# A change to a kernel

A Trainium2 kernel in raw Bass. Each change is traced through the code before it is run; then its result is given, and at the end why.

## The inputs

From the reference program:

~~~python
kernel_name = 'mk_adaln_attn_ffn_d1_seqx_r4_c9ca4f'
~~~

The reference program's inputs, by name, type and shape:

~~~text
x: float32 [4, 512, 512]
fside_BxSxS_0: float32 [4, 512, 512]
cond_512: float32 [4, 128]
L0_cond_w: float32 [512]
L0_cond_u: float32 [512]
L0_attn_ln1_g: float32 [512]
L0_attn_ln1_b: float32 [512]
L0_attn_ln2_g: float32 [512]
L0_attn_ln2_b: float32 [512]
L0_attn_tm_w: float32 [512]
L0_attn_tm_u: float32 [512]
L0_attn_tm_mu_r: float32 [512]
L0_attn_tm_mu_k: float32 [512]
L0_attn_tm_mu_v: float32 [512]
L0_attn_tm_Wr: float32 [512, 512]
L0_attn_tm_Wk: float32 [512, 512]
L0_attn_tm_Wv: float32 [512, 512]
L0_attn_tm_Wout: float32 [512, 512]
L0_attn_cm_mu_r: float32 [512]
L0_attn_cm_mu_k: float32 [512]
L0_attn_cm_Wr: float32 [512, 512]
L0_attn_cm_Wk: float32 [512, 512]
L0_attn_cm_Wv: float32 [512, 512]
L0_cond2_w: float32 [512]
L0_cond2_u: float32 [512]
L0_ffn_gate_w: float32 [32, 512]
L0_ffn_gate_bias: float32 [32]
L0_ffn_fc1_w: float32 [256, 512]
L0_ffn_fc2_w: float32 [512, 256]
L0_ffn_w1: float32 [32, 256, 256]
L0_ffn_w2: float32 [32, 256, 256]
L0_ffn_shared_up_w: float32 [1024, 512]
L0_ffn_shared_down_w: float32 [512, 1024]
~~~

## The kernel

This version passes the check below. Parts that the changes do not touch are left out, as marked.

~~~python
import math
from contextlib import ExitStack
import concourse.bass as bass
from concourse import mybir
F32 = mybir.dt.float32
ALU = mybir.AluOpType
ACT = mybir.ActivationFunctionType
AX = mybir.AxisListType
P = 128
VECTORS = ['cond_w', 'cond2_w', 'cond_u', 'cond2_u', 'tm_u', 'ln1_g', 'ln1_b', 'ln2_g', 'ln2_b',
           'mu_r', 'mu_k', 'mu_v', 'cm_mu_r', 'cm_mu_k']
SQUARES = ['Wr', 'Wk', 'Wv', 'Wout', 'cWr', 'cWk', 'cWv']
# ... lines 13 to 17 left out
class Steps:
    def __init__(self, eng, sem):
        self.eng, self.sem, self.base, self.n = eng, sem, 0, 0
    def did(self, instruction):
        instruction.then_inc(self.sem, 1)
        self.n += 1
    def wait(self):
        self.eng.wait_ge(self.sem, self.base + self.n)
    def rebase(self, base):
        self.base, self.n = base, 0
def build(nc, A):
    B, C, T = A['xT'].shape
    K = C // P
    E = A['gateT'].shape[1]
    LAT = A['fc1T'].shape[1]
# ... lines 33 to 35 left out
    SH = A['upT'].shape[1]
    KS = SH // P
    TT = T // P
    NT = B * TT
# ... lines 40 to 44 left out
    q2_dram = nc.dram_tensor("q2_scratch", [B, C, T], F32).ap()
    slots_in = nc.dram_tensor("slots_in", [SLOT_BLOCKS, P, LAT], F32).ap()
    slots_out = nc.dram_tensor("slots_out", [SLOT_BLOCKS, P, LAT], F32).ap()
    xs_dram = nc.dram_tensor("xs_scratch", [B, C, T], F32).ap()
    ctx = ExitStack()
    with ctx:
# ... lines 51 to 54 left out
        def place(*dims):
            n = math.prod(dims)
            at = top[0]
            top[0] += (n + 7) // 8 * 8
            assert top[0] <= limit, (top[0], limit)
            v = arena[:, at:at + n]
            if len(dims) == 1:
                return v
            names = 'abcd'[:len(dims)]
            return v.rearrange(f"p ({' '.join(names)}) -> p {' '.join(names)}",
                               **{c: d for c, d in zip(names, dims)})
        def sem(name):
            return ctx.enter_context(nc.semaphore(name))
        ones = place(P)
# ... lines 69 to 71 left out
        out_scale = small[:, 4:8]
# ... lines 73 to 86 left out
        MR, MK, MV = (place(K, T) for _ in range(3))
        NR, NK = (place(K, T) for _ in range(2))
# ... lines 89 to 99 stand in the diff
        EU, EUV = (place(2, T) for _ in range(2))
        F = place(2, 2, T)
        INV = place(T)
        Q2 = place(2, T)
        ZROW = NR[:, 0, 0:LAT]
# ... lines 105 to 109 left out
        def bank(n):
            return psum[:, n, :]
        S = {n: sem(n) for n in '''
            params_loaded ones_ready cond_summed cond_ready coeffs_ready
            keys_clipped keys_exp ev_ready euv_ready fwd_done bwd_done den_ready num_ready inv_ready scaled_by_inv fin_done
            gates_ready
            q2_stored0 q2_stored1 k_loaded0 k_loaded1
            xa_loaded0 xa_loaded1 sigx_ready y_ready y_tile
            z1_ready sq1_ready mean1_done var1_done rs1_ready norm1_ready h1_ready mix1_ready
            z2_ready sq2_ready mean2_done var2_done rs2_ready norm2_ready h2_ready mix2_ready
            r_mm k_mm v_mm o_mm r2_mm k2_mm v2_mm
            r_evac k_evac v_evac o_evac r2_evac k2_evac k2_ready v2_evac
            xf_loaded qf_loaded0 qf_loaded1 xnew_ready xnew_sig xs_ready xs_stored0 xs_stored1
            dve_step act_step sp_settled
            up_loaded down_loaded fg_loaded bias_loaded fg_mm logits_copied rows_copied sig_ready
            selected ranked routed ident_ready slots_zeroed0 slots_zeroed1 zero_ready scattered
            up_mm up_relu up_ready down_mm down_evac w1_loaded w2_loaded
            xg_loaded0 xg_loaded1 xg_loaded2 xg_loaded3 y_stored0 y_stored1 y_stored2 y_stored3
# ... lines 128 to 130 left out
        w_loaded = {n: sem("loaded_" + n) for n in SQUARES}
        xs_in = [sem(f"xs_in{b}") for b in range(B)]
        gathered = [sem(f"gathered{q}") for q in range(4)]
        def item(i, half, b, k, w, par):
            return dict(i=i, half=half, b=b, k=k, w=w, par=par, prev=None)
        first_items = [item(k, k // 2, 0, k, 0, k % 2) for k in range(K)]
        ORDER = [(1, 0)] + [(0, k) for k in range(K)] + [(1, k) for k in range(1, K)]
        def body_items(b):
            return [item(K + 8 * b + j, 2 + 4 * b + j // 2, b if w else b + 1, k, w, j % 2) for j, (w, k) in enumerate(ORDER)]
        def last_items(b):
            return [item(K + 8 * b + k, 2 + 4 * b + k // 2, b, k, 1, k % 2) for k in range(K)]
        def view(dram, b):
            return dram[b].rearrange("(k p) t -> p k t", p=P)
# ... lines 144 to 148 left out
        XS = place(B, K, T)
        UPW = place(K, SH)
# ... lines 151 to 157 left out
        FG = place(K, LAT + E)
        BIAS = place(E)
        SC = place(NT, E)
        assert top[0] <= region2 + K * T
        SB, SEL, EQ, PRE, RM, CW = (place(NT, E) for _ in range(6))
# ... lines 163 to 176 left out
        STRICT = place(P)
# ... lines 178 to 199 left out
        after = top[0]
        top[0] = end2
        XGB = place(4, 2, LAT)
        YO = place(4, 2, LAT)
# ... lines 204 to 208 left out
        def ld(sp, dst, name):
            return sp.dma_start(dst, A[name].rearrange("(k p) d -> p k d", p=P))
        def load_shared(sp):
            ld(sp, UPW, 'upT').then_inc(S['up_loaded'], 16)
            ld(sp, DOWNW, 'downT').then_inc(S['down_loaded'], 16)
        def pair(dram, i):
            return dram[bass.ds(2 * i, 2)].rearrange("c p d -> p c d")
        def xg_load(sp, i, q, h):
            if not (isinstance(i, int) and i < 4):
                sp.wait_ge(S['t1_mm'], i - 3)
                sp.sem_inc(S['sp_settled'], 1)
            sp.dma_start(XGB[:, q], pair(slots_in, i)).then_inc(S[f'xg_loaded{q}'], 16)
        def y_store(sp, i, q, h):
# ... lines 222 to 242 stand in the diff
            quarter = E // 4
            def load_w1(n):
# ... lines 245 to 269 left out
            ld(sp, UPW, 'upT').then_inc(S['up_loaded'], 16)
            for b in range(2, B):
                sp.dma_start(XS[:, b], view(xs_dram, b)).then_inc(xs_in[b], 16)
            ld(sp, DOWNW, 'downT').then_inc(S['down_loaded'], 16)
            ld(sp, FC2, 'fc2T').then_inc(S['fc2_loaded'], 16)
            for b in range(B):
                for m in range(K):
                    sp.wait_ge(S['out_ready'], 4 * b + m + 1)
                    sp.dma_start(view(A['out'], b)[:, m, :], XN[:, b, m]).then_inc(S['out_stored0'], 16)
            sp.wait_ge(S['out_stored0'], 16 * B * K)
        def part3_pool(pool):
            pool.wait_ge(S['xs_stored0'], 16 * 2 * B)
            pool.wait_ge(S['xs_stored1'], 16 * 2 * B)
            pool.wait_ge(S['v2_mm'], 4 * B)
            pool.memset(IDENT, 0.0)
            pool.memset(STRICT, 1.0).then_inc(S['ident_ready'], 1)
            pool.wait_ge(S['ident_ready'], 1)
# ... lines 287 to 291 left out
            pool.iota(ICOL, pattern=[[1, NB]], base=0, channel_multiplier=0,
                      allow_small_or_imprecise_dtypes=True).then_inc(S['ident_ready'], 1)
            pool.wait_ge(S['routed'], 1)
            pool.wait_ge(S['rows_copied'], NT)
# ... lines 296 to 299 left out
            for n in range(NT):
                for j in range(TOPK):
                    pool.indirect_dma_start(rows_in, bass.IndirectOffsetOnAxis(ap=POSU[:, n, j:j + 1], axis=0),
# ... lines 303 to 306 left out
            for n in range(NT):
                if n >= 4:
                    pool.wait_ge(S['combined'], n - 3)
                for j in range(TOPK):
# ... lines 311 to 327 stand in the diff
                    ins = pe.matmul(bank(FG_BANK[n])[:, 0:LAT + E], XS[:, b, k, tt * P:(tt + 1) * P], FG[:, k],
                                    start=(k == 0), stop=(k == K - 1))
                ins.then_inc(S['fg_mm'], 1)
        def logits(act, tiles):
            for n in tiles:
                act.wait_ge(S['fg_mm'], n + 1)
                act.activation(SC[:, n], bank(FG_BANK[n])[:, LAT:LAT + E], ACT.Copy).then_inc(S['logits_copied'], 1)
        def rows(dve, tiles):
            for n in tiles:
                dve.wait_ge(S['logits_copied'], n + 1)
                dve.tensor_copy(XLR[:, n], bank(FG_BANK[n])[:, 0:LAT]).then_inc(S['rows_copied'], 1)
        def part2_pe(pe):
            def product(out, w, x, m, kt):
# ... lines 341 to 354 stand in the diff
                    n = K * b + m
# ... lines 356 to 367 stand in the diff
                                       max_val=E - 1, skip_runtime_bounds_check_because="the routing caps it")
                        for c in range(2)]
            def t1(i, q, h):
                pe.wait_ge(S[f'xg_loaded{q}'], 16 * h + 16)
                if not (isinstance(i, int) and i < 2):
# ... lines 373 to 378 left out
            def m1(i, q, h, e):
                pe.wait_ge(S['xT_copied'], i + 1)
                if not (isinstance(i, int) and i < 2):
                    pe.wait_ge(S['h_relu'], i - 1)
                for c in range(2):
                    for k in range(KL):
                        ins = pe.matmul(bank(2 + q % 2)[:, c * INTER:(c + 1) * INTER], XTB[:, q % 2, c, k],
                                        W1[:, bass.ds(e[c], 1), k].rearrange("p o i -> p (o i)"),
# ... lines 387 to 433 left out
            def latent(b):
# ... lines 435 to 443 left out
                for m in range(K):
# ... lines 445 to 447 left out
                    product(bank(7), FC2, [YL[:, k] for k in range(KL)], m, KL).then_inc(S['fc2_mm'], 1)
            pe.wait_ge(S['y_copied'], NP)
            shared(2)
            pe.wait_ge(S['fc2_loaded'], 16)
            latent(0)
            shared(3)
# ... lines 454 to 460 stand in the diff
            act.activation(SC, SC, ACT.Sigmoid).then_inc(S['sig_ready'], 1)
            def shared(b):
                for m in range(KS):
                    n = KS * b + m
                    act.wait_ge(S['up_mm'], n + 1)
                    if m == 0 and b:
                        act.wait_ge(S['down_mm'], K * b)
                    act.activation(HS[:, m], bank(n % 3), ACT.Relu).then_inc(S['up_relu'], 1)
                    if m % 2:
                        act.wait_ge(S['up_relu'], n + 1)
                        act.activation(HS[:, m - 1:m + 1], HS[:, m - 1:m + 1], ACT.Square).then_inc(S['up_ready'], 1)
            shared(0)
            shared(1)
            def relu(i, q, h):
                act.wait_ge(S['m1_mm'], i + 1)
                if not (isinstance(i, int) and i < 2):
# ... lines 477 to 508 left out
            shared(2)
            shared(3)
        def part2_dve(dve, step):
# ... lines 512 to 518 stand in the diff
            dve.memset(RM, 1.0)
            dve.memset(MANY, 1.0)
# ... lines 521 to 526 left out
            dve.wait_ge(S['bias_loaded'], 16)
            bias = BIAS.rearrange("p (o e) -> p o e", o=1).to_broadcast([P, NT, E])
            did(dve.tensor_tensor(SB, SC, bias, ALU.add))
# ... lines 530 to 551 left out
            dve.tensor_tensor(SEL, SB, eighth, ALU.is_gt)
            did(dve.tensor_tensor(EQ, SB, eighth, ALU.is_equal))
            dve.tensor_reduce(CNT, SEL, AX.X, ALU.add)
# ... lines 555 to 560 left out
            ins = dve.tensor_tensor(SEL, SEL, EQ, ALU.add)
            ins.then_inc(S['selected'], 1)
            dve.wait_ge(S['selected'], 1)
            did(dve.tensor_tensor(CW, SEL, SC, ALU.mult))
            did(dve.tensor_reduce(TOT, CW, AX.X, ALU.add))
# ... lines 566 to 572 stand in the diff
            total = INC[:, :, NT - 1:NT].to_broadcast([P, E, NT])
            ramp = JCOL.rearrange("p (o j) -> p o j", o=1).to_broadcast([P, E, NT])
            dve.wait_ge(S['ident_ready'], 2)
# ... lines 576 to 583 left out
            did(dve.tensor_tensor(SB, SB, SEL, ALU.mult))
            for n in range(NT):
# ... lines 586 to 591 stand in the diff
            did(dve.tensor_tensor(EQ3, EQ3, CW.rearrange("p n (o e) -> p n o e", o=1).to_broadcast([P, NT, TOPK, E]), ALU.mult))
            did(dve.tensor_reduce(W8, EQ3, AX.X, ALU.add))
# ... lines 594 to 597 left out
            down(dve, 1)
            def xT(i, q, h):
                dve.wait_ge(S['t1_mm'], i + 1)
                if not (isinstance(i, int) and i < 2):
# ... lines 602 to 660 left out
        def down(dve, b):
            for m in range(K):
                down_tile(dve, b, m)
        block = ctx.enter_context(nc.Block())
        @block.sync
        def _(sp):
            sp.dma_start(vec, A['vectors'].rearrange("p (v k) -> p v k", k=K)).then_inc(S['params_loaded'], 16)
            sp.dma_start(condT, A['condT']).then_inc(S['params_loaded'], 16)
            def settle():
                sp.sem_inc(S['sp_settled'], 1)
            def load_key(it):
# ... lines 672 to 675 left out
                sp.dma_start(KV[:, par], view(A['fT'], it['b'])[:, it['k'], :]).then_inc(S[f'k_loaded{par}'], 16)
            def store_q2(it):
# ... lines 678 to 680 left out
                sp.dma_start(view(q2_dram, it['b'])[:, it['k'], :], Q2[:, ring]).then_inc(S[f'q2_stored{ring}'], 16)
            def load_x(b, k):
                if not (isinstance(b, int) and b == 0 and k < 2):
                    sp.wait_ge(S['y_tile'], 4 * b + k - 1)
                settle()
                sp.dma_start(XA[:, k % 2], view(A['xT'], b)[:, k, :]).then_inc(S[f'xa_loaded{k % 2}'], 16)
            def load_x_again(b):
                if not (isinstance(b, int) and b == 0):
                    sp.wait_ge(S['xnew_ready'], 4 * b)
                    settle()
                sp.dma_start(XF, view(A['xT'], b)).then_inc(S['xf_loaded'], 16)
            def load_final(b, m):
                if m == 0:
# ... lines 694 to 711 stand in the diff
                if z == 0:
                    sp.wait_ge(S['zero_ready'], 1)
                sp.dma_start(slots_in[z * per:(z + 1) * per].rearrange("i p d -> p i d"),
                             ZROW.rearrange("p (o d) -> p o d", o=1).to_broadcast([P, per, LAT]))\
                  .then_inc(S[f'slots_zeroed{z % 2}'], 16)
            def iteration(b, prev, nxt, before):
                items = body_items(b) if nxt else last_items(b)
                for n, it in enumerate(items):
                    if n + 1 < len(items):
                        load_key(items[n + 1])
                    elif nxt:
                        load_key(last_items(b + 1)[0])
                    earlier = items[n - 1] if n else before
                    if earlier is not None and earlier['w'] == 1:
                        store_q2(earlier)
                    if not prev:
# ... lines 728 to 734 left out
                    if prev and n == (5 if nxt else 1):
                        load_x_again(b - 1)
                        load_final(b - 1, 0)
# ... lines 738 to 743 stand in the diff
                load_key(it)
            for n in SQUARES[:3]:
                sp.dma_start(W[n], A[n].rearrange("(k p) d -> p k d", p=P)).then_inc(w_loaded[n], 16)
            for it in first_items[2:]:
                load_key(it)
            load_key(body_items(0)[0])
            load_x(0, 0)
            load_x(0, 1)
            for n in SQUARES[3:]:
                sp.dma_start(W[n], A[n].rearrange("(k p) d -> p k d", p=P)).then_inc(w_loaded[n], 16)
            load_x(0, 2)
            load_x(0, 3)
            iteration(0, False, True, None)
            with sp.Fori(1, B - 1) as b:
# ... lines 758 to 766 stand in the diff
        def _(pool):
            def mid(it):
                i, par = it['i'], it['par']
                pool.wait_ge(S['keys_exp'], i + 1)
                if not (isinstance(i, int) and i < 2):
# ... lines 772 to 783 left out
            def gate_product(b, m):
                pool.wait_ge(S['k_evac'], 4 * b + m + 1)
# ... lines 786 to 806 stand in the diff
            step = Steps(act, S['act_step'])
            act.wait_ge(S['params_loaded'], 32)
# ... lines 809 to 826 left out
            def slot(it, nx):
                if nx is not None:
                    pre(nx)
                post(it)
            def gates(b, m):
                act.wait_ge(S['gates_ready'], 4 * b + m)
                act.wait_ge(S['r_mm'], 4 * b + m + 1)
                act.activation(SRt, bank(RKV[m % 2][0]), ACT.Sigmoid).then_inc(S['r_evac'], 1)
                act.wait_ge(S['k_mm'], 4 * b + m + 1)
                act.activation(SKt, bank(RKV[m % 2][1]), ACT.Sigmoid, bias=tmu[:, m:m + 1]).then_inc(S['k_evac'], 1)
            def square(which, b):
                act.wait_ge(S[f'z{which}_ready'], b + 1)
                if which == 2:
                    for q in range(2):
                        act.wait_ge(S[f'slots_zeroed{q}'], 16 * ZEROS // 2)
                dst = MR if which == 1 else NR
                act.activation(dst, H[:, :, 1:T + 1], ACT.Square).then_inc(S[f'sq{which}_ready'], 1)
            def rsqrt(which, b):
                act.wait_ge(S[f'var{which}_done'], b + 1)
                step.did(act.activation(RS, bank(6), ACT.Ln, bias=eps_col))
                step.wait()
                act.activation(RS, RS, ACT.Exp, scale=-0.5).then_inc(S[f'rs{which}_ready'], 1)
            def affine(which, b):
                act.wait_ge(S[f'norm{which}_ready'], b + 1)
                for k in range(K):
                    ins = act.activation(H[:, k, 1:T + 1], H[:, k, 1:T + 1], ACT.Identity,
                                         scale=V(f'ln{which}_g', k), bias=V(f'ln{which}_b', k))
                ins.then_inc(S[f'h{which}_ready'], 1)
            def sig_x(b, ks=range(K)):
                for k in ks:
                    act.wait_ge(S[f'xa_loaded{k % 2}'], 16 * (2 * b + k // 2 + 1))
                    act.activation(XA[:, k % 2], XA[:, k % 2], ACT.Sigmoid).then_inc(S['sigx_ready'], 1)
            def receptance2(b, m):
                act.wait_ge(S['r2_mm'], 4 * b + m + 1)
                if m == 0:
                    act.wait_ge(S['xnew_ready'], 4 * b)
                act.activation(R2S[:, m], bank(R2_BANK[m]), ACT.Sigmoid).then_inc(S['r2_evac'], 1)
            def key2(b, m):
                act.wait_ge(S['k2_mm'], 4 * b + m + 1)
# ... lines 866 to 871 left out
            def sig_new(b):
                for m in range(K):
                    act.wait_ge(S['xnew_ready'], 4 * b + m + 1)
                    if not (isinstance(b, int) and b == 0 and m == 0):
                        act.wait_ge(S['xs_ready'], 4 * b + max(0, m - 1))
                    act.activation((TMP, RS)[m % 2], XN[:, bass.ds(b, 1), m].rearrange("p o t -> p (o t)"), ACT.Sigmoid).then_inc(S['xnew_sig'], 1)
# ... lines 878 to 883 left out
            def ln_exp():
                act.preload_act_table_set("natural_log_exp_and_others")
            def iteration(b, prev, nxt):
                items = body_items(b) if nxt else last_items(b)
# ... lines 888 to 907 left out
                if prev:
                    for m in range(K):
                        receptance2(b - 1, m)
                if nxt:
                    sig_x(b + 1, (2, 3))
                    ln_exp()
                    slot(items[5], nexts[5])
                if prev:
                    for m in range(K):
                        key2(b - 1, m)
                if nxt:
                    square(1, b + 1)
                    slot(items[6], nexts[6])
                    slot(items[7], nexts[7])
                    rsqrt(1, b + 1)
                    affine(1, b + 1)
                if prev:
                    sig_new(b - 1)
            ln_exp()
            pre(first_items[0])
# ... lines 928 to 934 stand in the diff
                iteration(b, True, True)
                assert step.n == one, step.n
            step.rebase(base + one * (B - 2))
            iteration(B - 1, True, False)
            logits(act, range(0, 2))
            square(2, B - 1)
            logits(act, range(2, 4))
# ... lines 942 to 948 stand in the diff
                key2(B - 1, m)
# ... lines 950 to 952 left out
        def _(dve):
# ... lines 954 to 957 left out
            dve.memset(ones, 1.0).then_inc(S['ones_ready'], 1)
# ... lines 959 to 962 left out
            dve.memset(ones, 1.0 / C).then_inc(S['ones_ready'], 1)
            step.did(dve.tensor_scalar(decay_b, tf, 0.5, 0.5, ALU.mult, ALU.add))
            step.did(dve.tensor_scalar(out_scale, tf, -0.2, -0.8, ALU.mult, ALU.add))
# ... lines 966 to 1010 left out
            def fin(it):
                i, k, par = it['i'], it['k'], it['par']
                dve.wait_ge(S['scaled_by_inv'], i + 1)
                if it['w'] and not (isinstance(it['b'], int) and it['b'] == 0 and k < 2):
                    dve.wait_ge(S[f'q2_stored{k % 2}'], 16 * (2 * it['b'] + k // 2))
                dst = Q2[:, k % 2] if it['w'] else xn(it['b'], k)
                dve.scalar_tensor_tensor(dst, F[:, par, 1], 2.0, F[:, par, 0], ALU.subtract, ALU.mult)\
                   .then_inc(S['fin_done'], 1)
            def slot(it):
                fwd(it)
                if it['next'] is not None:
                    clip(it['next'])
                dve.wait_ge(S['fwd_done'], it['i'] + 1)
                step.did(dve.tensor_scalar(F[:, it['par']], F[:, it['par']], rest[:, it['w'], it['k'], bass.ds(it['b'], 1)],
                                           None, ALU.mult))
                if it['prev'] is not None:
                    fin(it['prev'])
                bwd(it)
            def product(b, m):
# ... lines 1030 to 1037 stand in the diff
                    ins = dve.scalar_tensor_tensor(xn(b, k), XA[:, k % 2], out_scale[:, bass.ds(b, 1)], xn(b, k),
                                                   ALU.mult, ALU.mult)
                    ins.then_inc(S['y_tile'], 1)
            def residual(b, m):
                dve.wait_ge(S['o_mm'], 4 * b + m + 1)
                dve.tensor_tensor(xn(b, m), xn(b, m), bank(O_BANK[m]), ALU.add).then_inc(S['o_evac'], 1)
            def center(which, b):
                dve.wait_ge(S[f'mean{which}_done'], b + 1)
                mean = psum[:, 5:6, :].to_broadcast([P, K, T])
                dve.tensor_tensor(H[:, :, 1:T + 1], xn_all(b), mean, ALU.subtract).then_inc(S[f'z{which}_ready'], 1)
            def normalise(which, b):
                dve.wait_ge(S[f'rs{which}_ready'], b + 1)
                step.did(dve.scalar_tensor_tensor(TMP, bank(6), eps_col, RS, ALU.add, ALU.mult))
                step.wait()
                step.did(dve.tensor_tensor(TMP, TMP, RS, ALU.mult))
                step.wait()
                step.did(dve.tensor_scalar(TMP, TMP, -0.5, 1.5, ALU.mult, ALU.add))
                step.wait()
                step.did(dve.tensor_tensor(RS, RS, TMP, ALU.mult))
                step.wait()
                rs = RS.rearrange("p (o t) -> p o t", o=1).to_broadcast([P, K, T])
                dve.tensor_tensor(H[:, :, 1:T + 1], H[:, :, 1:T + 1], rs, ALU.mult)\
                   .then_inc(S[f'norm{which}_ready'], 1)
            def mixes(which, b, between=lambda n: None):
                dve.wait_ge(S[f'h{which}_ready'], b + 1)
                names, outs = ((['mu_r', 'mu_k', 'mu_v'], [MR, MK, MV]) if which == 1 else
                               (['cm_mu_r', 'cm_mu_k'], [NR, NK]))
                diff = outs[-1]
                step.did(dve.tensor_tensor(diff, H[:, :, 1:T + 1], H[:, :, 0:T], ALU.subtract))
                step.wait()
                for n, (name, out) in enumerate(zip(names, outs)):
                    for k in range(K):
                        ins = dve.scalar_tensor_tensor(out[:, k], diff[:, k], V(name, k), H[:, k, 0:T],
                                                       ALU.mult, ALU.add)
                    ins.then_inc(S[f'mix{which}_ready'], 1)
                    between(n)
# ... lines 1074 to 1077 left out
            def x_new(b, m):
                dve.wait_ge(S['v2_evac'], 4 * b + m + 1)
                step.did(dve.tensor_tensor(xn(b, m), xn(b, m), R2S[:, m], ALU.add))
                dve.wait_ge(S['xf_loaded'], 16 * (b + 1))
                step.wait()
                dve.tensor_tensor(xn(b, m), xn(b, m), XF[:, m], ALU.add).then_inc(S['xnew_ready'], 1)
# ... lines 1084 to 1090 stand in the diff
                    x_new(b, m)
            def x_sides(b, ms):
                for m in ms:
                    x_side(b, m)
            def chain(items, before, following):
                for n, it in enumerate(items):
                    it['prev'] = items[n - 1] if n else before
                    it['next'] = items[n + 1] if n + 1 < len(items) else following
                return items
            def iteration(b, prev, nxt, before):
                items = chain(body_items(b) if nxt else last_items(b), before, last_items(b + 1)[0] if nxt else None)
                if prev:
                    center(2, b - 1)
                slot(items[0])
                product(b, 0)
                if prev:
                    normalise(2, b - 1)
                slot(items[1])
                product(b, 1)
# ... lines 1110 to 1127 left out
                if prev:
                    for m in range(K):
                        final_a(b - 1, m)
                if nxt:
                    mixes(1, b + 1, between=lambda n: residual(b, n) if n < 2 else None)
                    residual(b, 2)
                    residual(b, 3)
                else:
                    for m in range(K):
                        residual(b, m)
                if prev:
                    x_new_all(b - 1)
                    x_sides(b - 1, range(K))
            chain(first_items, None, last_items(0)[0])
            clip(first_items[0])
            for it in first_items:
                slot(it)
            fin(first_items[-1])
            y_stage(0)
# ... lines 1147 to 1153 stand in the diff
                iteration(b, True, True, body_items(b - 1)[-1])
# ... lines 1155 to 1167 stand in the diff
            x_sides(B - 1, range(K))
            part2_dve(dve, step)
        @block.tensor
        def _(pe):
            def product(out, w, x, m, kt, done):
                for k in range(kt):
                    ins = pe.matmul(out, w[:, k, m * P:(m + 1) * P], x[:, k], start=(k == 0), stop=(k == kt - 1))
                ins.then_inc(done, 1)
            pe.wait_ge(S['ones_ready'], 1)
            pe.wait_ge(S['params_loaded'], 32)
            pe.matmul(bank(7)[:, 0:B], ones, condT, start=True, stop=True).then_inc(S['cond_summed'], 1)
            pe.wait_ge(S['ones_ready'], 2)
            def xn(b):
# ... lines 1181 to 1191 stand in the diff
                src = MR if which == 1 else NR
                pe.wait_ge(S[f'sq{which}_ready'], b + 1)
                for k in range(K):
                    ins = pe.matmul(bank(6), ones, src[:, k], start=(k == 0), stop=(k == K - 1))
                ins.then_inc(S[f'var{which}_done'], 1)
            def rkv(b, m):
                later = not (isinstance(b, int) and b == 0)
                if later and m == 1:
                    pe.wait_ge(S['o_evac'], 4 * b)
                for n, (name, src, done, evac) in enumerate((('Wr', MR, 'r_mm', 'r_evac'), ('Wk', MK, 'k_mm', 'k_evac'),
                                                             ('Wv', MV, 'v_mm', 'v_evac'))):
                    if isinstance(b, int) and b == 0 and m == 0:
# ... lines 1204 to 1208 left out
                    product(bank(RKV[m % 2][n]), W[name], src, m, K, S[done])
            def o_proj(b):
# ... lines 1211 to 1213 left out
                for m in range(K):
                    if not (isinstance(b, int) and b == 0):
# ... lines 1216 to 1219 left out
                    if m == 3:
                        pe.wait_ge(S['o_evac'], 4 * b + 1)
                    product(bank(O_BANK[m]), W['Wout'], PROD, m, K, S['o_mm'])
            def r2(b):
                pe.wait_ge(S['mix2_ready'], 2 * b + 1)
                if not (isinstance(b, int) and b == B - 1):
                    pe.wait_ge(S['r_evac'], 4 * b + 8)
                    pe.wait_ge(S['k_evac'], 4 * b + 8)
                if isinstance(b, int) and b == 0:
                    for n in ('cWr', 'cWk', 'cWv'):
                        pe.wait_ge(w_loaded[n], 16)
                for m in range(K):
# ... lines 1232 to 1239 stand in the diff
                for m in range(K):
                    if m >= 2:
                        pe.wait_ge(S['r2_evac'], 4 * b + m - 1)
                    product(bank(K2_BANK[m]), W['cWk'], NK, m, K, S['k2_mm'])
            def v2(b, m):
# ... lines 1245 to 1247 left out
                product(bank(V2_BANK[m]), W['cWv'], K2S, m, K, S['v2_mm'])
            def iteration(b, prev, nxt):
                rkv(b, 0)
                if prev:
                    mean(2, b - 1)
                rkv(b, 1)
                if prev:
                    var(2, b - 1)
                rkv(b, 2)
                rkv(b, 3)
                if prev:
                    r2(b - 1)
                    k2(b - 1)
                if nxt:
                    mean(1, b + 1)
                if prev:
                    v2(b - 1, 0)
                    v2(b - 1, 1)
                if nxt:
                    var(1, b + 1)
                if prev:
                    v2(b - 1, 2)
                    v2(b - 1, 3)
                o_proj(b)
            mean(1, 0)
            var(1, 0)
            iteration(0, False, True)
# ... lines 1275 to 1285 stand in the diff
                v2(B - 1, m)
            part2_pe(pe)
def kernel(**inputs):
# ... lines 1289 to 1291 left out
    f = {n: np.asarray(v) for n, v in inputs.items()}
# ... lines 1293 to 1296 left out
    arrays = {
# ... lines 1298 to 1301 left out
        'cWv': f['L0_attn_cm_Wv'].T, 'gateT': f['L0_ffn_gate_w'].T, 'bias': f['L0_ffn_gate_bias'],
        'fc1T': f['L0_ffn_fc1_w'].T, 'fc2T': f['L0_ffn_fc2_w'].T,
# ... lines 1304 to 1314 left out
~~~

## The check

Each version is built for the chip and then run in the instruction-level simulator with its race detector on. The run must end, and the outputs must be finite and agree with the reference within bounds. A version can fail by a data race, a semaphore race, a deadlock, NaN or inf, wrong values, a read of memory that it has not written, or a refusal by the build. The simulator fills memory that was never written with NaN and refuses most reads of bytes that still belong to an earlier tile.

## Change 1, to the kernel above

~~~diff
--- before.py
+++ after.py
@@ -89,11 +89,16 @@
         PROD = place(K, T)
         R2S = place(K, T)
         K2S = MK
-        SRt, SKt = (place(T) for _ in range(2))
+        SIGS = place(2, T)
+        SRt, SKt = SIGS[:, 0], SIGS[:, 1]
         XA = place(2, T)
         XF = place(K, T)
         QF = place(2, T)
         RS, TMP = (place(T) for _ in range(2))
+        def q2_again(b, m):
+            return SIGS[:, m - 2] if isinstance(b, int) and b == B - 1 and m >= 2 else QF[:, m % 2]
+        def xs_out(b, m):
+            return XS[:, b, m] if isinstance(b, int) and b == B - 1 else QF[:, m % 2]
         at_keys = top[0]
         KV = place(2, T)
         EK, EV = (place(T) for _ in range(2))
@@ -222,21 +227,22 @@
             sp.wait_ge(S['y_copied'], i + 1)
             sp.sem_inc(S['sp_settled'], 1)
             sp.dma_start(pair(slots_out, i), YO[:, q]).then_inc(S[f'y_stored{q}'], 16)
-        def part2_early_sp(sp):
-            sp.wait_ge(S['v_mm'], 4 * B)
-            ld(sp, FG[:, :, 0:LAT], 'fc1T').then_inc(S['fg_loaded'], 16)
-            ld(sp, FG[:, :, LAT:], 'gateT').then_inc(S['fg_loaded'], 16)
-            sp.dma_start(BIAS, A['bias'].partition_broadcast(P)).then_inc(S['bias_loaded'], 16)
+        def part2_early_sp(sp, bs):
+            if 0 in bs:
+                sp.wait_ge(S['v_mm'], 4 * B)
+                ld(sp, FG[:, :, 0:LAT], 'fc1T').then_inc(S['fg_loaded'], 16)
+                ld(sp, FG[:, :, LAT:], 'gateT').then_inc(S['fg_loaded'], 16)
+                sp.dma_start(BIAS, A['bias'].partition_broadcast(P)).then_inc(S['bias_loaded'], 16)
             for q in range(2):
-                sp.wait_ge(S[f'xs_stored{q}'], 16 * 2 * (B - 1))
-            for b in range(B - 1):
+                sp.wait_ge(S[f'xs_stored{q}'], 16 * 2 * (bs[-1] + 1))
+            for b in bs:
                 sp.dma_start(XS[:, b], view(xs_dram, b)).then_inc(xs_in[b], 16)
-            sp.wait_ge(S['k2_mm'], 4 * B)
-            ld(sp, UPW, 'upT').then_inc(S['up_loaded'], 16)
+            if 0 not in bs:
+                sp.wait_ge(S['k2_mm'], 4 * B)
+                ld(sp, UPW, 'upT').then_inc(S['up_loaded'], 16)
         def part2_sp(sp):
             sp.wait_ge(S['xs_stored0'], 16 * 2 * B)
             sp.wait_ge(S['xs_stored1'], 16 * 2 * B)
-            sp.dma_start(XS[:, B - 1], view(xs_dram, B - 1)).then_inc(xs_in[B - 1], 16)
             ld(sp, DOWNW, 'downT').then_inc(S['down_loaded'], 16)
             w1 = A['w1T'].rearrange("e (k p) i -> p e k i", p=P)
             w2 = A['w2T'].rearrange("e (k p) i -> p e k i", p=P)
@@ -311,17 +317,17 @@
                     pool.indirect_dma_start(GB[:, n % 4, j], None, rows_out,
                                             bass.IndirectOffsetOnAxis(ap=POSU[:, n, j:j + 1], axis=0))\
                         .then_inc(gathered[n % 4], 16)
-        FG_BANK = [n % 3 if n < 9 else 5 + n % 3 for n in range(NT)]
+        FG_BANK = [n % 3 if n < 8 else 5 + n % 3 for n in range(NT)]
         def fg_tiles(pe, tiles):
             for n in tiles:
                 b, tt = divmod(n, TT)
                 if n == 0:
                     pe.wait_ge(S['fg_loaded'], 32)
                 if tt == 0:
-                    pe.wait_ge(xs_in[b], 16)
-                if n == 11:
+                    pe.wait_ge(*((xs_in[b], 16) if b < B - 1 else (S['xs_ready'], 4 * B)))
+                if n == 8:
                     pe.wait_ge(S['v2_evac'], 4 * B)
-                if 3 <= n < 9 or n >= 12:
+                if 3 <= n < 8 or n >= 11:
                     pe.wait_ge(S['rows_copied'], n - 2)
                     pe.wait_ge(S['logits_copied'], n - 2)
                 for k in range(K):
@@ -341,14 +347,15 @@
                 for k in range(kt):
                     ins = pe.matmul(out, w[:, k, m * P:(m + 1) * P], x[k], start=(k == 0), stop=(k == kt - 1))
                 return ins
-            def shared(b):
+            def shared(b, between=lambda: None):
                 pe.wait_ge(S['up_loaded'], 16 if b < 2 else 32)
-                pe.wait_ge(xs_in[b], 16 if b < 2 else 32)
+                pe.wait_ge(xs_in[b], 32 if b == 2 else 16)
                 for m in range(KS):
                     n = KS * b + m
                     if n >= 3:
                         pe.wait_ge(S['up_relu'], n - 2)
                     product(bank(n % 3), UPW, [XS[:, b, k] for k in range(K)], m, K).then_inc(S['up_mm'], 1)
+                between()
                 pe.wait_ge(S['up_ready'], KS // 2 * (b + 1))
                 pe.wait_ge(S['down_loaded'], 16 if b < 2 else 32)
                 for m in range(K):
@@ -356,12 +363,14 @@
                     if n >= 2:
                         pe.wait_ge(S['down_evac'], n - 1)
                     product(bank(3 + n % 2), DOWNW, [HS[:, k] for k in range(KS)], m, KS).then_inc(S['down_mm'], 1)
-            fg_tiles(pe, range(9, NT))
-            shared(0)
-            pe.wait_ge(S['selected'], 1)
-            pe.wait_ge(S['ident_ready'], 2)
-            pe.matmul(bank(5), STRICT, SEL.rearrange("p n e -> p (n e)"), start=True, stop=True)
-            pe.matmul(bank(6), ones, SEL.rearrange("p n e -> p (n e)"), start=True, stop=True).then_inc(S['ranked'], 1)
+            fg_tiles(pe, range(8, NT))
+            def ranks():
+                pe.wait_ge(S['selected'], 1)
+                pe.wait_ge(S['ident_ready'], 2)
+                pe.matmul(bank(5), STRICT, SEL.rearrange("p n e -> p (n e)"), start=True, stop=True)
+                pe.matmul(bank(6), ones, SEL.rearrange("p n e -> p (n e)"), start=True, stop=True)\
+                  .then_inc(S['ranked'], 1)
+            shared(0, ranks)
             shared(1)
             def experts(i):
                 return [nc.values_load(EBU[0:1, bass.ds(2 * i + c, 1)], engines=(mybir.EngineType.PE,), min_val=0,
@@ -454,7 +463,7 @@
             for b in range(1, B):
                 latent(b)
         def part2_act(act, step):
-            logits(act, range(9, NT))
+            logits(act, range(8, NT))
             act.wait_ge(S['xs_stored0'], 16 * 2 * B)
             act.wait_ge(S['xs_stored1'], 16 * 2 * B)
             act.wait_ge(S['logits_copied'], NT)
@@ -512,7 +521,7 @@
             def did(ins):
                 step.did(ins)
                 step.wait()
-            rows(dve, range(9, NT))
+            rows(dve, range(8, NT))
             dve.wait_ge(S['xs_stored0'], 16 * 2 * B)
             dve.wait_ge(S['xs_stored1'], 16 * 2 * B)
             dve.memset(LOWER, 0.0)
@@ -566,7 +575,6 @@
             did(dve.reciprocal(TOT, TOT))
             did(dve.tensor_scalar(TOT, TOT, ROUTED_SCALE, None, ALU.mult))
             did(dve.tensor_tensor(CW, CW, over(TOT), ALU.mult))
-            down(dve, 0)
             dve.wait_ge(S['ranked'], 1)
             did(dve.tensor_scalar(COL, bank(6).rearrange("p (n e) -> p e n", n=NT), float(C), None, ALU.mult))
             did(dve.tensor_tensor_scan(flat(INC), flat(RM2), flat(COL), 0.0, ALU.mult, ALU.add))
@@ -586,6 +594,7 @@
                 ins = dve.max(T8[:, n], SB[:, n])
             did(ins)
             dve.tensor_scalar(POSU, T8, -1.0, None, ALU.add).then_inc(S['routed'], 1)
+            down(dve, 0)
             slot_rows = SB.rearrange("p n (o e) -> p n o e", o=1).to_broadcast([P, NT, TOPK, E])
             eight = T8.rearrange("p n (j o) -> p n j o", o=1).to_broadcast([P, NT, TOPK, E])
             did(dve.tensor_tensor(EQ3, slot_rows, eight, ALU.is_equal))
@@ -694,18 +703,20 @@
                     sp.wait_ge(S['q2_stored0'], 16 * (2 * b + 2))
                     sp.wait_ge(S['q2_stored1'], 16 * (2 * b + 2))
                     settle()
-                if not (isinstance(b, int) and b == 0 and m < 2):
+                if isinstance(b, int) and b == B - 1 and m >= 2:
+                    sp.wait_ge(S['gates_ready'], 4 * B)
+                elif not (isinstance(b, int) and b == 0 and m < 2):
                     sp.wait_ge(S[f'xs_stored{m % 2}'], 16 * (2 * b + m // 2))
                 settle()
-                sp.dma_start(QF[:, m % 2], view(q2_dram, b)[:, m, :]).then_inc(S[f'qf_loaded{m % 2}'], 16)
+                sp.dma_start(q2_again(b, m), view(q2_dram, b)[:, m, :]).then_inc(S[f'qf_loaded{m % 2}'], 16)
             def store_xs(b, m):
                 sp.wait_ge(S['xs_ready'], 4 * b + m + 1)
                 settle()
-                sp.dma_start(view(xs_dram, b)[:, m, :], QF[:, m % 2]).then_inc(S[f'xs_stored{m % 2}'], 16)
+                sp.dma_start(view(xs_dram, b)[:, m, :], xs_out(b, m)).then_inc(S[f'xs_stored{m % 2}'], 16)
             def final(b):
                 for m in range(K):
                     store_xs(b, m)
-                    if m + 2 < K:
+                    if m + 2 < K and not (isinstance(b, int) and b == B - 1):
                         load_final(b, m + 2)
             def zero_slots(z):
                 per = SLOT_BLOCKS // ZEROS
@@ -738,6 +749,7 @@
                         load_final(b - 1, 1)
                 if not nxt:
                     store_q2(items[-1])
+                    part2_early_sp(sp, range(B - 2))
                 if prev:
                     final(b - 1)
             for it in first_items[:2]:
@@ -758,9 +770,9 @@
                 iteration(b, True, True, body_items(b - 1)[-1])
             iteration(B - 1, True, False, body_items(B - 2)[-1])
             load_x_again(B - 1)
-            load_final(B - 1, 0)
-            load_final(B - 1, 1)
-            part2_early_sp(sp)
+            for m in range(K):
+                load_final(B - 1, m)
+            part2_early_sp(sp, range(B - 2, B - 1))
             final(B - 1)
             part2_sp(sp)
         @block.gpsimd
@@ -786,21 +798,21 @@
                 if m == 0 and not (isinstance(b, int) and b == 0):
                     pool.wait_ge(S['o_mm'], 4 * b)
                 pool.tensor_tensor(PROD[:, m], SRt, SKt, ALU.mult).then_inc(S['gates_ready'], 1)
-            def slots(items, following, b=None):
+            FIRST, USUAL = {1: (0,), 3: (1,), 5: (2, 3)}, {0: (0,), 1: (1,), 2: (2, 3)}
+            def slots(items, following, b=None, gates={}):
                 for n, it in enumerate(items):
                     nx = items[n + 1] if n + 1 < len(items) else following
-                    if b is not None and n < 3:
-                        for m in ((0,), (1,), (2, 3))[n]:
-                            gate_product(b, m)
+                    for m in gates.get(n, ()):
+                        gate_product(b, m)
                     if nx is not None:
                         mid(nx)
                     post(it)
             mid(first_items[0])
             slots(first_items, last_items(0)[0])
-            slots(body_items(0), last_items(1)[0], 0)
+            slots(body_items(0), last_items(1)[0], 0, FIRST)
             with pool.Fori(1, B - 1) as b:
-                slots(body_items(b), last_items(b + 1)[0], b)
-            slots(last_items(B - 1), None, B - 1)
+                slots(body_items(b), last_items(b + 1)[0], b, USUAL)
+            slots(last_items(B - 1), None, B - 1, USUAL)
             part3_pool(pool)
         @block.scalar
         def _(act):
@@ -928,7 +940,22 @@
             for it, nx in zip(first_items, first_items[1:] + [last_items(0)[0]]):
                 slot(it, nx)
             front(0)
-            iteration(0, False, True)
+            items = body_items(0) + [last_items(1)[0]]
+            for n in range(8):
+                if n in (1, 3):
+                    gates(0, n // 2)
+                    ln_exp()
+                if n == 5:
+                    gates(0, 2)
+                    sig_x(1, (0, 1))
+                    gates(0, 3)
+                    sig_x(1, (2, 3))
+                    ln_exp()
+                if n == 6:
+                    square(1, 1)
+                slot(items[n], items[n + 1])
+            rsqrt(1, 1)
+            affine(1, 1)
             base, one = step.n, 8 + 2
             with act.Fori(1, B - 1) as b:
                 step.rebase(base + one * (b - 1))
@@ -942,7 +969,7 @@
             rsqrt(2, B - 1)
             logits(act, range(4, 6))
             affine(2, B - 1)
-            logits(act, range(6, 9))
+            logits(act, range(6, 8))
             for m in range(K):
                 receptance2(B - 1, m)
             for m in range(K):
@@ -1030,8 +1057,8 @@
                 dve.wait_ge(S['gates_ready'], 4 * b + m + 1)
                 dve.wait_ge(S['v_mm'], 4 * b + m + 1)
                 dve.tensor_tensor(PROD[:, m], PROD[:, m], bank(RKV[m % 2][2]), ALU.mult).then_inc(S['v_evac'], 1)
-            def y_stage(b):
-                for k in range(K):
+            def y_stage(b, ks=range(K)):
+                for k in ks:
                     dve.wait_ge(S['sigx_ready'], 4 * b + k + 1)
                     if k == 0:
                         dve.wait_ge(S['fin_done'], K if isinstance(b, int) and b == 0 else 8 * b + 1)
@@ -1084,7 +1111,7 @@
             def x_side(b, m):
                 dve.wait_ge(S['xnew_sig'], 4 * b + m + 1)
                 dve.wait_ge(S[f'qf_loaded{m % 2}'], 16 * (2 * b + m // 2 + 1))
-                dve.scalar_tensor_tensor(QF[:, m % 2], (TMP, RS)[m % 2], out_scale[:, bass.ds(b, 1)], QF[:, m % 2],
+                dve.scalar_tensor_tensor(xs_out(b, m), (TMP, RS)[m % 2], out_scale[:, bass.ds(b, 1)], q2_again(b, m),
                                          ALU.mult, ALU.mult).then_inc(S['xs_ready'], 1)
             def x_new_all(b):
                 for m in range(K):
@@ -1147,7 +1174,28 @@
             center(1, 0)
             normalise(1, 0)
             mixes(1, 0)
-            iteration(0, False, True, None)
+            items = chain(body_items(0), None, last_items(1)[0])
+            slot(items[0])
+            product(0, 0)
+            slot(items[1])
+            slot(items[2])
+            product(0, 1)
+            slot(items[3])
+            slot(items[4])
+            fin(items[4])
+            items[5]['prev'] = None
+            product(0, 2)
+            y_stage(1, (0, 1))
+            product(0, 3)
+            y_stage(1, (2, 3))
+            slot(items[5])
+            center(1, 1)
+            slot(items[6])
+            slot(items[7])
+            normalise(1, 1)
+            mixes(1, 1, between=lambda n: residual(0, n) if n < 2 else None)
+            residual(0, 2)
+            residual(0, 3)
             base, one = step.n, 8 * 3 + 2 * 4 + 2 + K
             with dve.Fori(1, B - 1) as b:
                 step.rebase(base + one * (b - 1))
@@ -1155,13 +1203,12 @@
                 assert step.n == one, (step.n, one)
             step.rebase(base + one * (B - 2))
             iteration(B - 1, True, False, body_items(B - 2)[-1])
-            rows(dve, range(0, 1))
             center(2, B - 1)
-            rows(dve, range(1, 4))
+            rows(dve, range(0, 4))
             normalise(2, B - 1)
             rows(dve, range(4, 6))
             mixes(2, B - 1)
-            rows(dve, range(6, 9))
+            rows(dve, range(6, 8))
             for m in range(K):
                 final_a(B - 1, m)
             x_new_all(B - 1)
@@ -1181,11 +1228,11 @@
                 return XN[:, bass.ds(b, 1)].rearrange("p o k t -> p (o k) t")
             def mean(which, b):
                 src = xn(b)
-                if which == 1:
-                    pe.wait_ge(S['y_tile'], 4 * b + 4)
-                else:
-                    pe.wait_ge(S['o_evac'], 4 * b + 4)
+                if not isinstance(b, int):
+                    pe.wait_ge(S['y_tile' if which == 1 else 'o_evac'], 4 * b + 4)
                 for k in range(K):
+                    if isinstance(b, int):
+                        pe.wait_ge(S['y_tile' if which == 1 else 'o_evac'], 4 * b + k + 1)
                     ins = pe.matmul(bank(5), ones, src[:, k], start=(k == 0), stop=(k == K - 1))
                 ins.then_inc(S[f'mean{which}_done'], 1)
             def var(which, b):
@@ -1232,8 +1279,8 @@
                     if m == 2 and not (isinstance(b, int) and b == B - 1):
                         pe.wait_ge(S['v_evac'], 4 * b + 8)
                     if m == 3 and isinstance(b, int) and b == B - 1:
-                        pe.wait_ge(S['rows_copied'], 9)
-                        pe.wait_ge(S['logits_copied'], 9)
+                        pe.wait_ge(S['rows_copied'], 8)
+                        pe.wait_ge(S['logits_copied'], 8)
                     product(bank(R2_BANK[m]), W['cWr'], NR, m, K, S['r2_mm'])
             def k2(b):
                 pe.wait_ge(S['mix2_ready'], 2 * b + 2)
@@ -1275,11 +1322,10 @@
             with pe.Fori(1, B - 1) as b:
                 iteration(b, True, True)
             iteration(B - 1, True, False)
-            fg_tiles(pe, range(0, 1))
             mean(2, B - 1)
-            fg_tiles(pe, range(1, 4))
+            fg_tiles(pe, range(0, 4))
             var(2, B - 1)
-            fg_tiles(pe, range(4, 9))
+            fg_tiles(pe, range(4, 8))
             r2(B - 1)
             k2(B - 1)
             for m in range(K):
~~~

### Trace

1. Hunks in order.
 - SIGS = place(2, T) replaces two place(T). New q2_again and xs_out pick SIGS and XS[:, B-1] for the last batch.
 - part2_early_sp is split by `bs`, and the XS[:, B-1] reload leaves part2_sp.
 - FG_BANK switches at n = 8, with its waits; batch B-1 waits `xs_ready`.
 - shared gains `between`; ranks moves inside shared(0); xs_in thresholds change.
 - Act and DVE ranges become (8, NT); DVE `down(dve, 0)` moves after `routed`.
 - load_final, store_xs and final change for batch B-1: q2_again, xs_out, a `gates_ready` wait.
 - SP calls part2_early_sp(range(B-2)) inside the last iteration, then all four load_final(B-1, m) together.
 - Pool, Act and DVE unroll iteration 0 with a new gate placement; y_stage takes `ks`.
 - x_side uses the new operands; PE mean waits tile by tile for integer b; fg/rows/logits ranges are regrouped.

2. Constants. The four shared calls and the four-per-batch counts give B = 4 and K = 4. ORDER has eight items, so body_items(0) holds i = 4..11. `FG_BANK` and the waits fit TT = 4, NT = 16.

3. SIGS. Two tiles of T occupy what two place(T) calls did. Is it free when SP writes it? `sp.wait_ge(S['gates_ready'], 4 * B)` asks for 16. Pool raises that on the product reading SRt and SKt of batch 3, m = 3, the last gate, and Act's writes precede that read. The bytes are free, and x_side m = 2, 3 reads them under the same helper.

4. XS[:, 3] as a DVE output. XS's address lines are left out. Whichever of the r, k, v and o weights lies there, DVE reaches x_side(3, m) after residual(3, ·), which waits `o_mm` 16, so r, k, v and o weights are finished. PE reads XS[:, 3] at n = 12 after `xs_ready` 16, and the stores wait `xs_ready` 13..16. The part2_sp reload gives xs_in[3] its 16 and xs_in[2] its second 16; shared(2) asks 32 and shared(3) asks 16. These agree.

5. Early SP loads. In iteration(3), after store_q2(items[-1]), `v_mm` 16 is awaited, then xs_stored 16*2*2 = 64, which final(0) and final(1) supply. Can SP stall before final(2)? v_mm 16 needs rkv(3, 3), fed by gates, keys and evacuations that Act, Pool and DVE do before x_sides(2). Keys and XF are issued already. No cycle. The second call waits 96, from final(2), then `k2_mm` 16, which does not need final(3).

6. FG banks. n = 0..7 use 0,1,2,0,1,2,0,1; n = 8 uses 7, 9 uses 5, 10 uses 6, 11 uses 7. n = 3..7 and n ≥ 11 wait n-2 copies, which covers the tile three earlier. n = 8 waits v2_evac 16. The r2 wait of 8 covers banks 0 to 2. On DVE, center(2, 3) and normalise(2, 3) precede the late rows, and v2_evac follows both, so banks 5 and 6 are free.

7. Ranks and down(0). Ranks runs after shared(0)'s up products and before its down products; it needs `selected` and `ident_ready`, neither of which needs down(0). DVE reaches `routed` through `ranked`, then does down(0). PE's third down product waits for down_evac 1, which now comes later but does come.

8. Iteration 0. Act does gates at n = 1, 3, 5, and Pool's FIRST uses the same n. DVE does product(0,0) after slot 0, product(0,1) after slot 2, product(0,2) after slot 4. y_stage(1) wants fin_done 8*1+1 = 9: four first items plus items 0..4, and fin(items[4]) is called explicitly, with items[5]['prev'] = None avoiding a repeat. SP's x loads are in left-out lines. mean's per-tile waits follow the DVE increments in order, and center of the preceding mean comes earlier in DVE's order.

9. The four load_final(3, m). m = 0 waits q2_stored 128 on both and xs_stored0 96, then starts a DMA into QF[:, 0] raising qf_loaded0. m = 1 waits xs_stored1 96 and raises qf_loaded1. m = 2 waits only `gates_ready` 16, long met, and starts a DMA into SIGS[:, 0] `.then_inc(S[f'qf_loaded{m % 2}'], 16)`: qf_loaded0 again. m = 3 does the same with qf_loaded1.
 DVE x_side(3, 0) waits qf_loaded0 ≥ 16*(6 + 0 + 1) = 112; x_side(3, 2) waits 128. Before m = 0 the semaphore is 96. Does anything make the m = 0 DMA finish before the m = 2 DMA starts?
 `settle()` only does sem_inc on sp_settled, and no qf_loaded wait stands on SP.

10. The old form: final issued load_final(b, m + 2) after store_xs(b, m), whose `xs_ready` wait followed x_side's use of the m load, and load_final then waited for `xs_stored`. That chain kept one load in flight per semaphore. For batch 3 the new `gates_ready` branch in load_final, the new `not (isinstance(b, int) and b == B - 1)` and the loop over m remove it.
 Is one queue enough? The Trainium skill's DMA page says completion is not FIFO per issuing engine, that each of up to 16 engines posts its own +1, and that two DMAs in flight on one semaphore can fill each other's count; it asks for one semaphore per in-flight slot. So 112 can be reached by some +1s from m = 0 and some from m = 2 while part of QF[:, 0] is still landing. The same holds for qf_loaded1.

11. Other shared counts. xs_stored0 and xs_stored1 for batch 3 also have two stores possibly in flight, but the waits after them ask for the total 128. fg_loaded waits the total 32. Those are sound.

12. Weighing. No deadlock is shown, and SIGS and XS are ordered. The fault is the wait at 112 on qf_loaded0 (and on qf_loaded1), which increments of two unordered DMAs can meet. The pair exists on every schedule, since all four loads are issued before x_side's result is asked for. The stale read of QF would be its consequence, so the forecast is a semaphore race; a data-race report on QF is the second possibility.

Verdict before the run: it fails with a semaphore race (chance of passing: 8 in 100).

### Result

The version failed with a semaphore race.

~~~text
SemaphoreRace: DVE (I-3874) waits for semaphore $158 qf_loaded0 >= 112, which can be met by SP (I-401) (incremented it to 112) and also by SP (I-407) (incremented it to 128): on hardware the wait may pass after either.
~~~

## Trying a fix

Steps 9 and 10 found it: I-401 fits the m = 0 load raising qf_loaded0 to 112, and I-407 the m = 2 load raising it to 128. The repair must land each earlier load first; qf_loaded1 needs the same. A wait in `load_final` serves both pairs without another semaphore.

~~~diff
--- before.py
+++ after.py
@@ -706,4 +706,5 @@
                 if isinstance(b, int) and b == B - 1 and m >= 2:
                     sp.wait_ge(S['gates_ready'], 4 * B)
+                    sp.wait_ge(S[f'qf_loaded{m % 2}'], 16 * (2 * b + m // 2))
                 elif not (isinstance(b, int) and b == 0 and m < 2):
                     sp.wait_ge(S[f'xs_stored{m % 2}'], 16 * (2 * b + m // 2))
~~~

For b = 3 and m = 2 or 3 the new wait is 16 * (6 + 1) = 112, the earlier load's full count. The increments to 128 are then ordered after those that DVE's wait at 112 counts. SP waits only on DMAs it already issued, so no cycle arises, and SIGS keeps the early loads. The remaining risk is a hidden fault in the regrouped iteration 0 or the earlier FG and XS loads, whose addresses are left out. Chance of passing: 82 in 100.

The patched version passed the check.

The run confirms that the wait at 112, for m = 2 and m = 3, removes the race; the patched version was not run on a chip. It cures the fault with more order than needed. "The repair must land each earlier load first" is too strong: semaphores of their own for the m = 2 and m = 3 loads would also do. The patch gives up each pair's overlap and holds SP's later commands. No address of XS or FG was tested alone.

## Why change 1 failed

The skill's DMA page gives the rule: two DMAs in flight must not share a semaphore that is waited on for the earlier one's count alone. A chip can therefore read part of `QF[:, 0]` before it lands; the page reports such stale reads on trn2 in one test program, and no chip run of this kernel is shown. Before the change, `store_xs(b, m)` kept the loads of a pair apart.

The trace in hindsight. The forecast before the change's run was right. Steps 9 and 10 decided it, and both hold. Step 1 is wrong in one point, without effect on the forecast: Pool does not unroll iteration 0, since `slots(body_items(0), last_items(1)[0], 0)` already stood outside its loop and only gained `FIRST`. Step 4 argued without the left-out address of XS, and step 8 left SP's x loads open; the failing run does not settle either, but the patched version leaves those lines alone and passes in the simulator. The data race on QF that step 12 kept as a second possibility was not the report. The `qf_loaded1` pair is ordered in the patched version as well.

To carry over. When a change issues DMAs earlier and drops the wait that separated two of them, check whether they share a semaphore that is waited on for an intermediate count; give the later DMAs their own semaphores, or issue the next one only after that wait has passed or after the earlier DMA's full count has arrived.
